# A change to a kernel

A Trainium2 kernel in raw Bass. Each change is traced through the code before it is run; then its result is given, and at the end why.

## The inputs

From the reference program:

~~~python
kernel_name = 'mk_conv_attn_hybrid_d4_conv_nchw384_r4_3f19fc'
~~~

The reference program's inputs, by name, type and shape:

~~~text
x: float32 [16, 96, 16, 16]
L0_conv_qkv_w: float32 [288, 96]
L0_conv_proj_w: float32 [96, 96]
L0_conv_proj_b: float32 [96]
L1_conv_Wq: float32 [96, 96]
L1_conv_Wk: float32 [96, 96]
L1_conv_Wv: float32 [96, 96]
L1_conv_head_w: float32 [6, 6]
L1_conv_gamma: float32 [6]
L1_conv_beta: float32 [6]
L1_conv_projW: float32 [96, 96]
L1_conv_projb: float32 [96]
L2_attn_w_attn: float32 [96, 288]
L2_attn_w_proj: float32 [96, 96]
L2_ffn_W1: float32 [384, 96]
L2_ffn_b1: float32 [384]
L2_ffn_W2: float32 [96, 384]
L2_ffn_b2: float32 [96]
L3_attn_qkv_w: float32 [288, 96]
L3_attn_qkv_b: float32 [288]
L3_attn_out_w: float32 [96, 96]
L3_attn_out_b: float32 [96]
L3_ffn_gate_w: float32 [96, 4]
L3_ffn_gate_b: float32 [4]
L3_ffn_w1: float32 [4, 96, 384]
L3_ffn_b1: float32 [4, 384]
L3_ffn_w2: float32 [4, 384, 96]
L3_ffn_b2: float32 [4, 96]
~~~

## The kernel

This version passes the check below. Parts that the changes do not touch are left out, as marked.

~~~python
import numpy as np
from contextlib import ExitStack
import concourse.bass as bass
from concourse import mybir
F32 = mybir.dt.float32
BF16 = mybir.dt.bfloat16
F32R = mybir.dt.float32r
ALU = mybir.AluOpType
ACT = mybir.ActivationFunctionType
AX = mybir.AxisListType
B, C, HH, WW = 16, 96, 16, 16
N = HH * WW
P = 128
NT = B * N // P
TPI = N // P
# ... lines 16 to 21 left out
NJ = HID // P
NG = 5
GI = B // NG
GT = GI * N
# ... lines 26 to 29 left out
START = 1
TR0 = 3
NEG = -1e30
ONE = C
# ... lines 34 to 61 left out
def hybrid_kernel(nc, x_d, w96_d, w128_d, out_d):
    ctx = ExitStack()
    with ctx:
        def sb(name, shape, dt=F32):
            return ctx.enter_context(nc.sbuf_tensor(name, shape, dt))
        sems = {}
        def sg(name):
            if name not in sems:
                sems[name] = ctx.enter_context(nc.semaphore(name))
            return sems[name]
        def own(l, what):
            return sg(f"l1_{what}" if l == 1 else f"causal_{what}")
        def upto(l, what, count):
            return own(l, what), count + (LOOP_ADDS[what] if l == 3 else 0)
        mix_d = nc.dram_tensor("l1_mix", [B, NH, N, HD], F32, kind="Internal").ap()
# ... lines 77 to 79 left out
        xc = sb("xc", [C, B * N])
        xn = sb("xn", [P, (B + 2) * N])
        tok_all = sb("tok", [P, TPI + NT, C])
        tok = tok_all[:, TPI:, :]
# ... lines 84 to 86 left out
        big = sb("big", [P, NJ * NG * GT])
# ... lines 88 to 92 left out
        chmv = sb("chmv", [P, NT, 2])
# ... lines 94 to 100 left out
        nmax = sb("nmax", [P, 2, 2, TPI])
        orec = sb("orec", [P, B + 1, TPI, NH])
        ob = sb("ob", [P, TPI, C])
# ... lines 104 to 111 stand in the diff
        ssq = sb("ssq", [P, 2, NH])
        var = sb("var", [P, 2, NH])
# ... lines 114 to 120 stand in the diff
            return w96[0:rows, a:b]
        def wb(name, rows=P):
            a, b = C128[name]
            return w128[0:rows, a:b]
        ident = wb("ident")
# ... lines 126 to 131 left out
        l0_xt = big[:, 0:NT * C].rearrange("p (t c) -> p t c", c=C)
        l0_bd = big[:, NT * C:NT * C + B * bd_w]
        l0_at = big[0:B * M, NT * C + B * bd_w:NT * C + B * bd_w + B * N]
# ... lines 135 to 140 left out
        pr2 = sb("pr2", [C, B, M, M])
        s64 = sb("s64", [C, 6, B * M])
        stft = sb("stft", [B * M, C])
# ... lines 144 to 149 stand in the diff
        NS = NE * NJ
        NB = B * N // 512
        w2hl = nc.alloc_sbuf_tensor_at("w2hl", [P, 2, NS * C], F32R, offset=big_at)
        hhl = nc.alloc_sbuf_tensor_at("hhl", [P, 4, 2, 512], F32R, offset=big_at + 2304 * 4)
        gates = big[0:C, 6400:6400 + 4096].rearrange("p (b e t) -> p b e t", b=2, e=NE)
        ytmp = big[0:C, 10496:10496 + 1024].rearrange("p (b t) -> p b t", b=2)
# ... lines 156 to 170 left out
        def _(sp):
            half = B * N // 4
            for i in range(4):
                sp.dma_start(xc[:, i * half:(i + 1) * half], x_d[:, i * half:(i + 1) * half]).then_inc(sg(f"x_loaded{i}"), 16)
            sp.dma_start(w128[:, :], w128_d).then_inc(sg("w128_loaded"), 16)
            sp.dma_start(w96[:, :], w96_d).then_inc(sg("w96_loaded"), 16)
            flat = mix_d.rearrange("i g q d -> (i g q d)").rearrange("(t p c) -> p t c", p=P, c=C)
            def stack(l, n, par):
                sp.wait_ge(*upto(l, "hi", n + 1))
                for t, (hq, hk) in enumerate(((0, 0), (0, 1), (1, 0), (1, 1))):
                    if t == 1:
                        sp.wait_ge(*upto(l, "lo", n + 1))
                    parts = hl[:, par, :, :, :].rearrange("c a h x -> c (a h) x")[:, hq:hk + 3:hk + 2 - hq, :]
                    for hh in range(2):
                        r0 = hh * 4 * HD + t * HD
# ... lines 186 to 207 stand in the diff
                for par in range(2):
                    sp.wait_ge(*upto(l, f"stacked{par}", STK * (B // 2 + 1)))
            def load_gates(t):
                sp.dma_start(gates[:, t % 2], gate_d[:, t * 512:(t + 1) * 512].unsqueeze(0).broadcast_to([C, NE, 512])).then_inc(sg(f"moe_gates{t % 2}"), 16)
            sp.wait_ge(sg("moe_gate_t"), 1)
            sp.dma_start(gate_d.rearrange("e (t k) -> (e t) k", k=P), gate_t).then_inc(sg("moe_gate_stored"), 16)
            sp.wait_ge(sg("moe_gate_stored"), 16)
            load_gates(0)
            load_gates(1)
            for t in range(NB):
                sp.wait_ge(sg("moe_sum"), NE * (t + 1))
                sp.dma_start(out_d[:, t * 512:(t + 1) * 512], xc[:, t * 512:(t + 1) * 512]).then_inc(sg("stored"), 16)
                if t + 2 < NB:
                    load_gates(t + 2)
            sp.wait_ge(sg("stored"), 16 * NB)
        @block.gpsimd
        def _(pool):
            nc.gpsimd.memset(ones[:, :], 1.0).then_inc(sg("ones_set"), 1)
            nc.gpsimd.memset(l0_bd, 0.0).then_inc(sg("bd_zeroed"), 1)
            nc.gpsimd.memset(xn[:, B * N:], 1.0).then_inc(sg("pad_set"), 1)
            pool.wait_ge(sg("pad_set"), 1)
            pool.sem_inc(sg("zeroed"), START)
            for n, t in enumerate((qh[C:P], xn[C:P, 0:B * N], xb[C:P], kh[C:P], oc[C:P], vh[:, :, :, :, :], qk[:, :, :, :, :].bitcast(F32),
                      tok_all[:, 0:TPI, :], on_all[:, 0:TPI, :])):
                pool.wait_ge(sg("zeroed"), START + n)
# ... lines 233 to 239 stand in the diff
            pool.wait_ge(sg("w128_loaded"), 16)
            nc.gpsimd.tensor_copy(identb[:, :], ident).then_inc(sg("bf_consts"), 1)
            nc.gpsimd.tensor_copy(maskb[:, :], wb("mask")).then_inc(sg("bf_consts"), 1)
            pool.wait_ge(sg("pad_set"), 1)
            def stage(l, n, par):
                pool.wait_ge(sg("pad_set"), 1)
                nc.gpsimd.tensor_copy(xb[0:C, par, :], xn[0:C, bass.ds(n * N, N)]).then_inc(own(l, "xb"), 1)
            def mix(l, n, par):
                pool.wait_ge(sg("l1_q_sb"), n + 1)
                for g in range(NH):
                    last = nc.gpsimd.tensor_tensor(qh[0:C, par, g, :], qs[:, :], wa("l1_hw", C)[:, g:g + 1].broadcast_to([C, N]), ALU.mult)
# ... lines 251 to 256 left out
            def square_sums(m):
# ... lines 258 to 264 left out
                link(nc.gpsimd.tensor_scalar(esq[:, :, :], esq[:, :, :], float(N // 2), None, ALU.mult))
                link(nc.gpsimd.tensor_tensor(esq[:, :, :], esq[:, :, :], e[:, :, :, 2], ALU.add))
                link(nc.gpsimd.tensor_tensor(esq[:, :, 0], esq[:, :, 0], esq[:, :, 1], ALU.add))
                link(nc.gpsimd.tensor_tensor(esq[:, :, 0], esq[:, :, 0], rec, ALU.mult))
                link(nc.gpsimd.tensor_tensor(esq[:, :, 0], esq[:, :, 0], rec, ALU.mult))
                nc.gpsimd.tensor_tensor(ssq[:, m % 2, :], esq[:, 0:NH, 0], esq[:, NH:, 0], ALU.add).then_inc(sg("l1_ssq"), 1)
            def scale_outputs(m):
# ... lines 272 to 274 left out
                link(nc.gpsimd.tensor_tensor(rs, rs, wb("l1_gamma"), ALU.mult))
                link(nc.gpsimd.tensor_scalar(add, rs, -1.0 / N, None, ALU.mult))
                link(nc.gpsimd.tensor_tensor(add, add, wb("l1_beta"), ALU.add))
# ... lines 278 to 290 stand in the diff
                if l == 1:
                    pool.wait_ge(sg("l0_res"), 8)
                    nc.gpsimd.memset(et[:, 3:NH], 1.0).then_inc(sg("et_set"), 1)
                for n in range(2):
                    if l != 2:
                        pool.wait_ge(sg(f"l{l}_xn"), n + 1 if l == 1 else 1)
                        stage(l, n, n)
# ... lines 298 to 301 left out
                if l == 3:
                    nc.gpsimd.tensor_copy(w2hl[:, 0, :], wb("f3_w2")).then_inc(sg("f3_w2hi"), 1)
                    pool.wait_ge(sg("f3_w2hi"), 1)
                    nc.gpsimd.tensor_tensor(w2hl[:, 1, :], wb("f3_w2"), w2hl[:, 0, :].bitcast(F32), ALU.subtract).then_inc(sg("f3_w2lo"), 1)
                if l == 1:
                    pool.wait_ge(sg("l1_v_ps"), 1)
                    stage(l, 2, 0)
                    for i in range(B):
# ... lines 310 to 337 stand in the diff
                            pool.wait_ge(*upto(l, "v_ps", i + 1))
                            stage(l, i + 2, par)
                if l == 1:
                    nc.gpsimd.tensor_copy(w1hl[:, 0, :], wa("f3_w1")).then_inc(sg("f3_whi"), 1)
                    pool.wait_ge(sg("f3_whi"), 1)
                    nc.gpsimd.tensor_tensor(w1hl[:, 1, :], wa("f3_w1"), w1hl[:, 0, :].bitcast(F32), ALU.subtract).then_inc(sg("f3_wlo"), 1)
                if l == 3:
                    pool.wait_ge(*upto(l, "et0", START + 3 * B))
                    pool.wait_ge(*upto(l, "et1", START + 3 * B))
                    pool.wait_ge(*upto(l, "added", B + 1 + START))
# ... lines 348 to 365 left out
        def _(act):
            for name in ["l1_et0", "l1_et1", "causal_et1"]:
                act.sem_inc(sg(name), START)
# ... lines 369 to 371 left out
            def norm_tail(name):
                norm_sqrt(name, P, NT)
                act.wait_ge(sg("norm_scale"), TURN[name] // 8 + 1)
                for g in range(9):
                    if g < 8:
                        t = 4 * g + 3
                        nc.scalar.activation(on[:, t, :], tok[:, t, :], ACT.Identity, bias=st[:, 6, t:t + 1],
                                             scale=st[:, 5, t:t + 1]).then_inc(sg("ln_ta"), 1)
                    if g >= 1:
                        act.wait_ge(sg("ln_t_ps"), TURN[name] + g)
                        nc.scalar.activation(xn[0:C, (g - 1) * 512:g * 512], ps[0:C, 4 + (g - 1) % 4, :], ACT.Copy).then_inc(sg("xn_copied"), 1)
            norm_sqrt("gn0", C, B)
            for g in range(8):
                act.wait_ge(sg("l0_xt_ps"), g + 1)
                nc.scalar.activation(l0_xt[:, g * 4:(g + 1) * 4, :], ps[:, 4 + g % 2, 0:4 * C].rearrange("p (t c) -> p t c", c=C),
                                     ACT.Copy).then_inc(sg("l0_xt"), 1)
            act.wait_ge(sg("l0_dve"), L0_DVE["l0_logit"])
            nc.scalar.activation(aff[:, :, :], a0[:, :, :], ACT.Exp, scale=C ** -0.5).then_inc(sg("l0_act"), 1)
            nc.scalar.activation(st[:, 5, :], st[:, 4, :], ACT.Exp, scale=-C ** -0.5).then_inc(sg("l0_act"), 1)
            act.wait_ge(sg("l0_ps"), L0_PS["l0_qkv_ps"])
            nc.scalar.activation(qkv0[:, :, :], ps[0:C, 2, 0:3 * B * M].rearrange("p (a b) -> p a b", a=3), ACT.Copy).then_inc(sg("l0_act"), 1)
            act.wait_ge(sg("l0_dve"), L0_DVE["l0_sc"])
            nc.scalar.activation(pr2[:, :, :, :], pr[:, :, :, :], ACT.Exp, scale=(C // H0) ** -0.5).then_inc(sg("l0_act"), 1)
            act.wait_ge(sg("l0_ps"), L0_PS["l0_proj_ps"])
            nc.scalar.activation(s64[:, 5, :], ps[0:C, 0, 0:B * M], ACT.Identity, bias=wa("l0_pb", C)).then_inc(sg("l0_act"), 1)
            act.wait_ge(sg("l0_ps"), L0_PS["l0_stft_ps"])
            nc.scalar.activation(stft[:, :], ps[0:B * M, 1, 0:C], ACT.Copy).then_inc(sg("l0_act"), 1)
            for g in range(8):
                act.wait_ge(sg("l0_at_ps"), g + 1)
                nc.scalar.activation(l0_at[:, g * 512:(g + 1) * 512], ps[0:B * M, 4 + g % 2, :], ACT.Copy).then_inc(sg("l0_at"), 1)
            def copy_probs(l, k, h, hh):
                w = len(blocks(l)) * P
                act.wait_ge(*upto(l, "tr", TR0 + 2 * k + hh + 1))
                nc.scalar.activation(et[:, h, 0:w], ps[:, 4 + hh, 0:w], ACT.Copy).then_inc(own(l, f"et{hh}"), 1)
# ... lines 406 to 417 left out
            def queries(l, n, par, m=0):
                act.wait_ge(*upto(l, "q_ps", n + 1))
                if l == 1:
                    if not isinstance(n, int) or n > 0:
                        act.wait_ge(sg("l1_qmix"), n)
                    nc.scalar.activation(qs[:, :], ps[0:C, 7, 0:N], ACT.Copy, scale=QS).then_inc(sg("l1_q_sb"), 1)
                    nc.scalar.activation(kh[0:C, par, :], ps[0:C, 7, N:2 * N], ACT.Copy).then_inc(sg("l1_k_sb"), 1)
                else:
                    if not isinstance(n, int) or l == 3:
                        act.wait_ge(*upto(l, f"stacked{par}", m * STK))
                    nc.scalar.activation(hl[:, par, :, 0, :], ps[0:C, 7, :].rearrange("p (a t) -> p a t", a=2), ACT.Copy).then_inc(own(l, "hi"), 1)
            def outputs_to_sbuf(l, i):
                act.wait_ge(*upto(l, "av", i + 2))
                nc.scalar.activation(ots[0:C, :, :], ps[0:C, 6, :].rearrange("p (a t) -> p a t", a=2), ACT.Copy).then_inc(own(l, "ot"), 1)
# ... lines 432 to 458 stand in the diff
                    act.wait_ge(sg("l1_var"), m + 1)
                    rs = sca[:, m % 2, 0, :]
                    nc.scalar.activation(rs, var[:, m % 2, :], ACT.Ln).then_inc(sg("l1_logs"), 1)
                    logs[0] += 1
                    act.wait_ge(sg("l1_logs"), logs[0])
                    nc.scalar.activation(rs, rs, ACT.Exp, scale=-0.5).then_inc(sg("l1_rs"), 1)
            for l in (1, 2, 3):
# ... lines 466 to 473 left out
                if l != 2:
                    queries(l, 0, 0)
                    queries(l, 1, 1)
                if l != 2:
                    exps(l, 0, 0, 0)
                def unit(j, k, i):
                    u, par = j % 3, j // 3
                    if l > 1 and u == 2:
                        outputs_by_channel(l, i - 1)
                    if l > 1 or k + 1 < 3 * B:
# ... lines 484 to 497 stand in the diff
                        copy_probs(l, k, 2 * u, 0)
                    if l == 1 or u != 0:
                        copy_probs(l, k, 2 * u + 1, 1)
                    if l == 1 and u == 1:
                        inverse_root(i)
# ... lines 503 to 509 left out
                            unit(j, it * 6 + j, it * 2 + j // 3)
                outputs_to_sbuf(l, B - 1)
# ... lines 512 to 525 stand in the diff
                        n = HID // NG
                        nc.scalar.activation(wa("f2_w1", C)[:, g * n:(g + 1) * n], wa("f2_w1", C)[:, g * n:(g + 1) * n], ACT.Sign,
                                             bias=s64[:, 1, g:g + 1]).then_inc(sg("f2_w1s"), 1)
                    for g in range(NG):
                        n = C // NG
                        v = wb("f2_w2").rearrange("p (j o) -> p j o", j=NJ)[:, :, g * n:(g + 1) * n]
                        nc.scalar.activation(v, v, ACT.Sign, bias=amax[:, 3, g:g + 1]).then_inc(sg("f2_w2s"), 1)
                    norm_tail("lnf2")
                    act.sem_inc(sg("f2_y1"), 6)
                    for step in F2_ACT:
                        g = int(step[1])
                        if step[0] == "c":
                            for b in range(2):
                                for j in range(NJ):
                                    act.wait_ge(sg("f2_y1_ps"), g * 6 + (b * NJ + j + 1))
                                    nc.scalar.activation(y1[:, j, g * GT + b * (GT // 2):g * GT + (b + 1) * (GT // 2)], ps[:, b * NJ + j, 0:GT // 2],
                                                         ACT.Copy).then_inc(sg("f2_y1"), 1)
# ... lines 543 to 545 left out
            for g in range(8):
                act.wait_ge(sg("xres_ps"), g + 1)
                nc.scalar.activation(xc[:, g * 512:(g + 1) * 512], ps[0:C, g % 4, :], ACT.Copy).then_inc(sg("xres"), 1)
            norm_tail("lnf3")
            def split_high(t):
                if t >= 2:
                    act.wait_ge(sg("moe_h_ps"), NS * (t - 1))
                nc.scalar.activation(xhl[:, t % 2, 0, :], xn[:, t * 512:(t + 1) * 512], ACT.Copy).then_inc(sg("moe_xhi"), 1)
# ... lines 554 to 559 left out
            nc.scalar.activation(gate[:, 1, :, :], gate[:, 0, :, :], ACT.Exp).then_inc(sg("f3_gexp"), 1)
# ... lines 561 to 571 left out
        def _(pe):
            for name in ["l1_tr", "causal_tr"]:
                pe.sem_inc(sg(name), TR0)
            mm = nc.tensor.matmul
            def group_sums(name):
                pe.wait_ge(sg("gn_mv"), NORM[name])
                mm(ps[0:C, 0, 0:B], wb("avg3", C), chmv[0:C, 0:B, 0], start=True, stop=True).then_inc(sg("gn_mg"), 1)
                pe.wait_ge(sg("gn_e"), NORM[name])
                mm(ps[0:C, 0, B:2 * B], wb("avg3", C), st[0:C, 1, 0:B], start=True, stop=True).then_inc(sg("gn_vg"), 1)
# ... lines 581 to 601 left out
                    last = nc.tensor.transpose(ps[:, 4 + g % 2, t * C:(t + 1) * C], xn[0:C, a:a + P], wb("ident", C)[:, 0:C])
# ... lines 603 to 625 left out
            mm(ps[0:C, 0, 0:B * M], wa("l0_p", C), s64[:, 4, :], start=True, stop=True).then_inc(sg("l0_ps"), 1)
            pe.wait_ge(sg("l0_act"), L0_ACT["l0_stf2"])
            nc.tensor.transpose(ps[0:B * M, 1, 0:C], s64[:, 5, :], wb("ident", C)[:, 0:C]).then_inc(sg("l0_ps"), 1)
# ... lines 629 to 636 left out
            for g in range(8):
# ... lines 638 to 640 left out
                mm(ps[0:C, 2 + g % 2, :], stft[:, :], l0_at[:, g * 512:(g + 1) * 512], start=True, stop=True).then_inc(sg("l0_out_ps"), 1)
# ... lines 642 to 660 left out
            def project_qk(l, n, par):
                pe.wait_ge(*upto(l, "xb", n + 1))
                if not isinstance(n, int) or n >= 2:
                    pe.wait_ge(*upto(l, "v_sb", n - 1))
                    parts_ready(l, n - 1)
                mm(ps[0:C, 7, 0:N], wa(f"l{l}_q"), xb[:, par, :], start=True, stop=True)
                mm(ps[0:C, 7, N:2 * N], wa(f"l{l}_k"), xb[:, par, :], start=True, stop=True).then_inc(own(l, "q_ps"), 1)
            def parts_ready(l, n):
                for what in ("q_sb", "k_sb") if l == 1 else ("hi", "lo"):
                    if l == 1:
                        pe.wait_ge(sg(f"l1_{what}"), n + 1)
                    else:
                        pe.wait_ge(*upto(l, what, n + 1))
            def project_v(l, n, par):
                for t in range(TPI):
                    last = mm(ps[:, 7, t * C:(t + 1) * C], xb[:, par, t * P:(t + 1) * P], wa(f"l{l}_v"), start=True, stop=True)
                last.then_inc(own(l, "v_ps"), 1)
# ... lines 678 to 682 left out
                        last = nc.tensor.transpose(ps[:, 6, a:a + C], ots[0:C, g, q * P:(q + 1) * P], wb("ident", C)[:, 0:C])
# ... lines 684 to 694 left out
            def weigh_values(l, par, g):
                for tc in range(TPI):
                    q0 = 0 if l == 1 or tc == 0 else P
                    for r in range(3):
                        last = mm(ps[32 * r:32 * (r + 1), 6, g * N + q0:(g + 1) * N], vh[:, par, tc, 3 * g + r, :],
# ... lines 700 to 707 left out
            def output_sums(m, copied):
                if 0 <= m < B:
                    pe.wait_ge(sg("l1_ot"), copied)
                    pe.wait_ge(sg("l1_ssq"), m + 1)
# ... lines 712 to 754 stand in the diff
                    pe.wait_ge(sg("l0_res"), 8)
                if l == 3:
# ... lines 757 to 763 left out
                if l != 2:
                    mm(ps[0:C, 6, :], ident[:, 0:C], xn[:, B * N:(B + 2) * N], start=True, stop=True)
                    project_qk(l, 0, 0)
# ... lines 767 to 773 left out
                def unit(j, k, i):
# ... lines 775 to 780 left out
                    if u == 0:
                        for hh in range(2):
                            pe.wait_ge(*upto(l, f"et{hh}", START + k))
                        weigh_values(l, npar, 1).then_inc(own(l, "av"), 1)
                    if l > 1 and u == 0:
                        pe.wait_ge(sg("causal_added"), i + (LOOP_ADDS["added"] if l == 3 else 0) + START)
                        project_qk(l, i + 2, par)
                    for hh in range(2):
# ... lines 789 to 792 left out
                        pe.wait_ge(*upto(l, f"et{hh}", START + k))
                        for b, (qc, tc) in enumerate(blocks(l)):
                            last = nc.tensor.transpose(ps[:, 4 + hh, b * P:(b + 1) * P], ee[:, u, hh, qc, tc * P:(tc + 1) * P], ident)
# ... lines 796 to 806 stand in the diff
                        if l == 1:
                            output_sums(i - 2, i + 1)
# ... lines 809 to 828 stand in the diff
                        else:
                            pe.wait_ge(*upto(l, "oc", i + 1))
# ... lines 831 to 840 left out
                for hh in range(2):
                    pe.wait_ge(*upto(l, f"et{hh}", START + 3 * B))
                weigh_values(l, (B - 1) % 2, 1).then_inc(own(l, "av"), 1)
                if l == 1:
                    output_sums(B - 2, B + 1)
                outputs(l, B - 1)
# ... lines 847 to 871 stand in the diff
                    project_outputs(l, B - 1)
                if l > 1:
# ... lines 874 to 876 left out
                    parts_ready(l, B + 1)
                    pe.wait_ge(*upto(l, "added", B + 1 + START))
                if l == 2:
                    pe.wait_ge(sg("f2_wsum"), 2)
                    mm(ps[0:C, 0, 0:NG], ones[0:C, 0:C], s64[:, 0, 0:NG], start=True, stop=True)
                    mm(ps[:, 1, 0:NG], ones[:, :], amax[:, 2, :], start=True, stop=True).then_inc(sg("f2_wtot"), 1)
# ... lines 883 to 948 left out
            nc.tensor.transpose(ps[:, 0, P:2 * P], gate[:, 0, :, :].rearrange("p t e -> p (t e)"), ident).then_inc(sg("moe_gate_ps"), 1)
# ... lines 950 to 956 left out
        def _(dve):
            dve.sem_inc(sg("causal_et0"), START)
            dve.sem_inc(sg("causal_added"), START)
# ... lines 960 to 989 left out
            def token_stats(tiles):
                for t in tiles:
                    last = V.bn_stats(chst[:, t, :], tok[:, t, :])
                link(last)
                for t in tiles:
                    last = V.bn_aggr(chmv[:, t, :], chst[:, t, :])
                return last
# ... lines 997 to 1014 left out
            V.tensor_scalar(stf[:, :], stf[:, :], 1.0 / (SB * SB), None, ALU.mult).then_inc(sg("l0_dve"), 1)
# ... lines 1016 to 1019 left out
            V.tensor_tensor(a0[:, :, :], lg, last_dim(st[:, 4, :], M), ALU.subtract).then_inc(sg("l0_dve"), 1)
# ... lines 1021 to 1024 left out
            V.tensor_tensor(aff[:, :, :], aff[:, :, :], last_dim(st[:, 7, :], M), ALU.mult).then_inc(sg("l0_dve"), 1)
# ... lines 1026 to 1034 left out
            V.tensor_tensor(s64[:, 2, :], ps[0:C, 3, 0:B * M], s64[:, 1, :], ALU.mult).then_inc(sg("l0_dve"), 1)
            dve.wait_ge(sg("l0_act"), L0_ACT["l0_qkv"])
            q0, k0, v0 = (qkv0[:, a, :].rearrange("p (i m) -> p i m", m=M) for a in range(3))
            V.tensor_tensor(pr[:, :, :, :], last_dim(q0, M), mid_dim(k0, 2, M), ALU.mult).then_inc(sg("l0_dve"), 1)
# ... lines 1039 to 1043 left out
            V.tensor_tensor(pr_f, sc, last_dim(s64[:, 3, :], M), ALU.subtract).then_inc(sg("l0_dve"), 1)
# ... lines 1045 to 1050 left out
            for g in range(8):
                dve.wait_ge(sg("l0_out_ps"), g + 1)
                V.tensor_tensor(xc[:, g * 512:(g + 1) * 512], ps[0:C, 2 + g % 2, :], xc[:, g * 512:(g + 1) * 512], ALU.add).then_inc(sg("l0_res"), 1)
# ... lines 1054 to 1064 left out
            def keys(l, n, par, m=0):
                if l > 1:
                    dve.wait_ge(*upto(l, "hi", n + 1))
                    if not isinstance(n, int) or l == 3:
                        dve.wait_ge(*upto(l, f"stacked{par}", m * STK))
                    V.tensor_tensor(hl[:, par, :, 1, :], ps[0:C, 7, :].rearrange("p (a t) -> p a t", a=2), hl[:, par, :, 0, :].bitcast(F32), ALU.subtract).then_inc(own(l, "lo"), 1)
            def values(l, n, par):
                dve.wait_ge(*upto(l, "v_ps", n + 1))
                if not isinstance(n, int) or n > 0:
                    dve.wait_ge(*upto(l, "av", n))
                src = ps[:, 7, 0:TPI * C].rearrange("p (t h d) -> p t h d", t=TPI, d=HD)
                V.tensor_copy(vh[:, par, :, :, 0:HD], src).then_inc(own(l, "v_sb"), 1)
            def normalise_outputs(l, i):
# ... lines 1078 to 1083 left out
                for q in range(TPI):
# ... lines 1085 to 1088 left out
                    last = V.tensor_tensor(dst.rearrange("p (h d) -> p h d", d=HD), src[:, q, :, 0:HD], last_dim(rec[:, q, :], HD), ALU.mult)
                last.then_inc(own(l, "on" if l > 1 else "added"), 1)
            def add_outputs(l, i):
                dve.wait_ge(*upto(l, "out_ps", i + 2))
                tv = tok_all[:, bass.ds(i * TPI + TPI, TPI), :]
                V.tensor_tensor(tv, ps[:, 7, 0:TPI * C].rearrange("p (t c) -> p t c", c=C), tv, ALU.add).then_inc(own(l, "added"), 1)
            def variance(m):
                if 0 <= m < B:
                    dve.wait_ge(sg("l1_ssq_ps"), m + 1)
                    if m >= 2:
                        dve.wait_ge(sg("l1_out"), m - 1)
# ... lines 1100 to 1115 stand in the diff
                    dve.wait_ge(sg("l1_xn"), B)
                    link(V.tensor_tensor(st[0:C, 7, 0:B], chmv[0:C, 0:B, 0], st[0:C, 5, 0:B], ALU.mult))
                    link(V.tensor_tensor(st[0:C, 7, 0:B], st[0:C, 7, 0:B], st[0:C, 6, 0:B], ALU.add))
                    link(V.tensor_scalar(st[0:C, 7, 0:B], st[0:C, 7, 0:B], float(N), None, ALU.mult))
# ... lines 1120 to 1122 left out
                if l != 2:
                    w = 2 if l == 1 else 3
                    V.tensor_scalar(wa(f"l{w}_q"), wa(f"l{w}_q"), QS, None, ALU.mult).then_inc(sg(f"l{w}_wq"), 1)
                    keys(l, 0, 0)
                    values(l, 0, 0)
# ... lines 1128 to 1130 left out
                def unit(j, k, i):
# ... lines 1132 to 1141 left out
                    if l > 1 and u == 0:
                        copy_probs(0)
                        keys(l, i + 2, par, it + 1)
                        copy_probs(1)
                    if l > 1 and u == 1:
                        values(l, i + 1, npar)
# ... lines 1148 to 1150 left out
                    if l == 1:
                        dve.wait_ge(sg("l1_exp"), 2 * k + 2)
                        if u == 0 and i >= 2:
                            dve.wait_ge(sg("l1_ssq"), i - 1)
                        for hh in range(2):
# ... lines 1156 to 1174 stand in the diff
                            unit(i % 2 * 3 + u, 3 * i + u, i)
                else:
# ... lines 1177 to 1179 left out
                normalise_outputs(l, B - 1)
                if l > 1:
# ... lines 1182 to 1196 stand in the diff
                    w2v = wb("f2_w2").rearrange("p (j o) -> p j o", j=NJ)
                    for j in range(NJ):
# ... lines 1199 to 1202 left out
                    V.tensor_scalar(s64[:, 1, 0:NG], ps[0:C, 0, 0:NG], -1.0 / (n1 * C), None, ALU.mult)
                    V.tensor_scalar(amax[:, 3, :], ps[:, 1, 0:NG], -1.0 / (n2 * HID), None, ALU.mult).then_inc(sg("f2_z"), 1)
                    V.memset(wa("f2_w1", C)[:, NG * n1:HID], 0.0).then_inc(sg("f2_w1z"), 1)
# ... lines 1206 to 1213 left out
                    for step in F2_DVE:
# ... lines 1215 to 1224 left out
                        elif what == "y":
                            if g == 0:
                                dve.wait_ge(sg("f2_w2s"), NG)
                            for b in range(2):
                                dve.wait_ge(sg("f2_y2_ps"), 2 * g + b + 1)
                                t0 = g * 6 + b * 3
                                V.tensor_tensor(y2[:, t0:t0 + 3, :], ps[:, 6 + b, 0:3 * C].rearrange("p (t c) -> p t c", c=C),
                                                mid_dim(wb("f2_b2"), 1, 3), ALU.add).then_inc(sg("f2_y2"), 1)
# ... lines 1233 to 1242 left out
            for t in range(2):
                dve.wait_ge(sg("moe_xhi"), t + 1)
                V.tensor_tensor(xhl[:, t, 1, :], xn[:, t * 512:(t + 1) * 512], xhl[:, t, 0, :].bitcast(F32), ALU.subtract).then_inc(sg("moe_x"), 1)
# ... lines 1246 to 1249 left out
            V.tensor_tensor(gl, gp, last_dim(st[:, 0, :], NE), ALU.subtract).then_inc(sg("f3_gl"), 1)
# ... lines 1251 to 1276 left out
            V.tensor_tensor(by_expert, ge, last_dim(st[:, 1, :], NE), ALU.mult).then_inc(sg("f3_gate"), 1)
            def split_low(t):
                dve.wait_ge(sg("moe_xhi"), t + 1)
                V.tensor_tensor(xhl[:, t % 2, 1, :], xn[:, t * 512:(t + 1) * 512], xhl[:, t % 2, 0, :].bitcast(F32), ALU.subtract).then_inc(sg("moe_x"), 1)
# ... lines 1281 to 1355 left out
~~~

## The check

Each version is built for the chip and then run in the instruction-level simulator with its race detector on. The run must end, and the outputs must be finite and agree with the reference within bounds. A version can fail by a data race, a semaphore race, a deadlock, NaN or inf, wrong values, a read of memory that it has not written, or a refusal by the build. The simulator fills memory that was never written with NaN and refuses most reads of bytes that still belong to an earlier tile.

## Change 1, to the kernel above

~~~diff
--- before.py
+++ after.py
@@ -104,8 +104,7 @@
         oc = sb("oc", [P, N])
         ee = sb("ee", [P, 3, 2, TPI, N])
         ots = sb("ots", [P, 2, N])
-        mixin = sb("mixin", [P, 2, TPI, C])
-        mixt = sb("mixt", [P, N])
+        onn = sb("onn", [P, 2, 4, C])
         w1hl = sb("w1hl", [P, 2, NE * HID], F32R)
         est = sb("est", [P, 2, TPI, NH, 6])
         esq = sb("esq", [P, TPI * NH, 2])
@@ -114,7 +113,7 @@
         eps = sb("eps", [P, 1])
         vsum = sb("vsum", [P, 2, C])
         sca = sb("sca", [P, 2, 2, NH])
-        lnr = sb("lnr", [P, TPI])
+        lnr = sb("lnr", [P, 2, 4])
         ps = ctx.enter_context(nc.psum_tensor("ps", [P, 8, 512], F32))
         def wa(name, rows=P):
             a, b = C96[name]
@@ -144,6 +143,7 @@
         xsr = big[0:C, 2048:2048 + B * P].rearrange("p (i r) -> p i r", r=P)
         et = big[:, 4096:4096 + NH * 2 * N].rearrange("p (h x) -> p h x", h=NH)
         xt = big[:, 4096:4096 + NT * C].rearrange("p (t c) -> p t c", c=C)
+        mixt = big[:, 10240:10240 + 1024].rearrange("p (a t) -> p a t", a=2)
         qh = big[:, 7168:7168 + 2 * NH * N].rearrange("p (a h t) -> p a h t", a=2, h=NH)
         y1 = big[:, :].rearrange("p (j t) -> p j t", j=NJ)
         y2 = on
@@ -186,22 +186,18 @@
                         sp.dma_start(qk[r0:r0 + HD, par, :, :, :].bitcast(F32),
                                      parts[hh * (C // 2):(hh + 1) * (C // 2)].bitcast(F32)).then_inc(own(l, f"stacked{par}"), 16)
             for m in range(B):
-                if m >= B - 4 and m < B - 2:
-                    stack(2, m - (B - 4), m % 2)
                 sp.wait_ge(sg("l1_out"), m + 1)
                 for q in range(TPI):
                     sp.dma_start(mix_d[m, :, q * P:(q + 1) * P, :].rearrange("g q d -> q g d"),
                                  on1[:, q, m + 1, :].rearrange("p (g d) -> p g d", d=HD)).then_inc(sg("l1_stored"), 16)
                 sp.wait_ge(sg("l1_stored"), 16 * TPI * (m + 1))
-                if m >= 2:
-                    sp.wait_ge(sg("l1_mt_ps"), m - 1)
-                sp.dma_start(mixin[:, m % 2, :, :], flat[:, m * TPI:(m + 1) * TPI, :]).then_inc(sg(f"l1_mixed{m % 2}"), 16)
-            for par in range(2):
-                sp.wait_ge(sg(f"l1_mixed{par}"), 16 * (B // 2))
+                sp.dma_start(tok[:, m * TPI:(m + 1) * TPI, :], flat[:, m * TPI:(m + 1) * TPI, :]).then_inc(sg(f"l1_mixed{m % 2}"), 16)
             for l in (2, 3):
-                if l == 3:
-                    stack(l, 0, 0)
-                    stack(l, 1, 1)
+                stack(l, 0, 0)
+                stack(l, 1, 1)
+                if l == 2:
+                    for par in range(2):
+                        sp.wait_ge(sg(f"l1_mixed{par}"), 16 * (B // 2))
                 with sp.Fori(0, B // 2) as it:
                     for par in range(2):
                         stack(l, it * 2 + (par + 2), par)
@@ -233,7 +229,7 @@
                 nc.gpsimd.memset(t, 0.0).then_inc(sg("zeroed"), 1)
             pool.wait_ge(sg("zeroed"), START + 9)
             for n, t in enumerate((xn[ONE:ONE + 1, :], xb[ONE:ONE + 1, :, :], oc[ONE:ONE + 1, :], vh[:, :, :, :, HD:HD + 1],
-                                   mixt[C:P, :])):
+                                   mixt[C:P, :, :])):
                 nc.gpsimd.memset(t, 1.0).then_inc(sg("ones_rows"), 1)
                 pool.wait_ge(sg("ones_rows"), n + 1)
             nc.gpsimd.memset(eps[:, :], 1e-5).then_inc(sg("eps_set"), 1)
@@ -278,13 +274,13 @@
                 nc.gpsimd.tensor_tensor(o, o, mid_dim(last_dim(rs, HD), 1, TPI), ALU.mult)
                 link(nc.gpsimd.tensor_tensor(vo, vo, last_dim(add, HD), ALU.mult))
                 nc.gpsimd.tensor_tensor(o, o, mid_dim(vo, 1, TPI), ALU.add).then_inc(sg("l1_out"), 1)
-            def normed_tokens(m):
-                pool.wait_ge(sg("l1_scale"), m + 1)
-                if m >= 1:
-                    pool.wait_ge(sg("l1_t_ps"), m)
-                for t in range(TPI):
-                    last = nc.gpsimd.tensor_scalar(ob[:, t, :], tok[:, m * TPI + t, :], chmv[:, m * TPI + t, 0:1], lnr[:, t:t + 1],
-                                                   ALU.subtract, ALU.mult)
+            def normed_tokens(g):
+                pool.wait_ge(sg("l1_scale"), g + 1)
+                if g >= 2:
+                    pool.wait_ge(sg("l1_t_ps"), g - 1)
+                for t in range(2, 4):
+                    a = g * 4 + t
+                    last = nc.gpsimd.tensor_scalar(onn[:, g % 2, t, :], tok[:, a, :], chmv[:, a, 0:1], lnr[:, g % 2, t:t + 1], ALU.subtract, ALU.mult)
                 last.then_inc(sg("l1_normed"), 1)
             for l in (1, 2, 3):
                 pool.wait_ge(sg("w96_loaded"), 16)
@@ -310,28 +306,26 @@
                         pool.wait_ge(sg("l1_s_ps"), i * 3 + 3)
                         if i + 2 < B:
                             mix(l, i + 2, i % 2)
-                        if i >= 4:
-                            normed_tokens(i - 4)
                         if i < B - 1:
                             pool.wait_ge(sg("l1_v_ps"), i + 2)
                             if i + 3 < B:
                                 stage(l, i + 3, (i + 1) % 2)
-                            else:
-                                pool.wait_ge(sg("l2_xn"), i + 4 - B)
-                                stage(2, i + 3 - B, (i + 1) % 2)
                         if i >= 2:
                             scale_outputs(i - 2)
                         if i >= 1:
                             square_sums(i - 1)
                     square_sums(B - 1)
                     scale_outputs(B - 2)
-                    normed_tokens(B - 4)
                     scale_outputs(B - 1)
-                    for m in range(B - 3, B):
-                        normed_tokens(m)
+                    for g in range(8):
+                        normed_tokens(g)
+                        if g < 2:
+                            pool.wait_ge(sg("l2_xn"), 1)
+                            pool.wait_ge(sg("l1_v_ps"), B)
+                            stage(2, g, g)
                 else:
                     if l == 2:
-                        pool.wait_ge(sg("l2_xn"), B)
+                        pool.wait_ge(sg("l2_xn"), 8)
                     with pool.Fori(0, B // 2) as it:
                         for par in range(2):
                             i = it * 2 + par
@@ -432,27 +426,29 @@
             def outputs_by_channel(l, i):
                 act.wait_ge(*upto(l, "oc_ps", i + 2))
                 nc.scalar.activation(oc[0:C, :], ps[0:C, 6, 0:N], ACT.Copy).then_inc(own(l, "oc"), 1)
-            def mixed_tokens(i):
-                m = i - 4
-                if 0 <= m < B:
-                    act.wait_ge(sg("l1_y_ps"), m + 1)
-                    nc.scalar.activation(tok[:, m * TPI:(m + 1) * TPI, :], ps[:, 7, 0:TPI * C].rearrange("p (t c) -> p t c", c=C),
-                                         ACT.Copy).then_inc(sg("l1_tok"), 1)
-                m = i - 5
-                if 0 <= m < B:
-                    act.wait_ge(sg("l1_t_ps"), m + 1)
-                    nc.scalar.activation(xn[0:C, m * N:(m + 1) * N], ps[0:C, 7, TPI * C:TPI * C + N], ACT.Copy).then_inc(sg("l2_xn"), 1)
             logs = [0]
-            def inverse_deviation(i):
-                m = i - 4
-                if 0 <= m < B:
-                    act.wait_ge(sg("l1_stats"), m + 1)
-                    if m >= 1:
-                        act.wait_ge(sg("l1_normed"), m)
-                    nc.scalar.activation(lnr[:, :], chmv[:, m * TPI:(m + 1) * TPI, 1], ACT.Ln, bias=eps[:, :]).then_inc(sg("l1_logs"), 1)
-                    logs[0] += 1
-                    act.wait_ge(sg("l1_logs"), logs[0])
-                    nc.scalar.activation(lnr[:, :], lnr[:, :], ACT.Exp, scale=-0.5).then_inc(sg("l1_scale"), 1)
+            def mixed_copy(g):
+                act.wait_ge(sg("l1_mt_ps"), g + 1)
+                if g >= 2:
+                    act.wait_ge(sg("l1_y_ps"), g - 1)
+                nc.scalar.activation(mixt[0:C, g % 2, :], ps[0:C, 4 + g % 2, :], ACT.Copy).then_inc(sg("l1_mt"), 1)
+            def mixed_tokens(g):
+                act.wait_ge(sg("l1_y_ps"), g + 1)
+                nc.scalar.activation(tok[:, g * 4:(g + 1) * 4, :], ps[:, 2 + g % 2, 0:4 * C].rearrange("p (t c) -> p t c", c=C),
+                                     ACT.Copy).then_inc(sg("l1_tok"), 1)
+            def inverse_deviation(g):
+                act.wait_ge(sg("l1_stats"), g + 1)
+                if g >= 2:
+                    act.wait_ge(sg("l1_normed"), g - 1)
+                    act.wait_ge(sg("l1_normed_v"), g - 1)
+                r = lnr[:, g % 2, :]
+                nc.scalar.activation(r, chmv[:, g * 4:(g + 1) * 4, 1], ACT.Ln, bias=eps[:, :]).then_inc(sg("l1_logs"), 1)
+                logs[0] += 1
+                act.wait_ge(sg("l1_logs"), logs[0])
+                nc.scalar.activation(r, r, ACT.Exp, scale=-0.5).then_inc(sg("l1_scale"), 1)
+            def normed_channels(g):
+                act.wait_ge(sg("l1_t_ps"), g + 1)
+                nc.scalar.activation(xn[0:C, g * 512:(g + 1) * 512], ps[0:C, g % 2, :], ACT.Copy).then_inc(sg("l2_xn"), 1)
             def inverse_root(i):
                 m = i - 2
                 if 0 <= m < B:
@@ -484,14 +480,9 @@
                         exps(l, k + 1, (j + 1) % 2, (u + 1) % 3)
                     if u == 0:
                         outputs_to_sbuf(l, i - 1)
-                    if l == 1 and u == 0:
-                        mixed_tokens(i)
                     if l == 1 and u == 1:
                         if i + 2 < B:
                             queries(l, i + 2, par)
-                        else:
-                            queries(2, i + 2 - B, par)
-                        inverse_deviation(i)
                     if l > 1 and u == 0:
                         queries(l, i + 2, par, (k - j) // 6 + 1 if isinstance(k, int) else it + 1)
                     if l == 1 or u == 1:
@@ -512,14 +503,21 @@
                 if l > 1:
                     outputs_by_channel(l, B - 1)
                 if l == 1:
-                    mixed_tokens(B)
                     inverse_root(B)
-                    inverse_deviation(B)
+                    for g in range(11):
+                        if g < 8:
+                            mixed_copy(g)
+                        if 1 <= g < 9:
+                            mixed_tokens(g - 1)
+                        if g == 2:
+                            inverse_root(B + 1)
+                        if 2 <= g < 10:
+                            inverse_deviation(g - 2)
+                        if g >= 3:
+                            normed_channels(g - 3)
+                        if g in (5, 7):
+                            queries(2, (g - 5) // 2, (g - 5) // 2)
                     exps(2, 0, 0, 0)
-                    inverse_root(B + 1)
-                    for i in range(B + 1, B + 5):
-                        mixed_tokens(i)
-                        inverse_deviation(i)
                 if l == 2:
                     act.wait_ge(sg("f2_z"), 1)
                     for g in range(NG):
@@ -712,43 +710,32 @@
                     pe.wait_ge(sg("l1_xsum"), 1)
                     mm(ps[:, 6, 4 * C:5 * C], xsr[:, m, :], wa("l1_v", C), start=True, stop=True)
                     mm(ps[:, 6, 5 * C:5 * C + NH], ones[:, :], ssq[:, m % 2, :], start=True, stop=True).then_inc(sg("l1_ssq_ps"), 1)
-            def mixed_to_channels(m):
-                if 0 <= m < B:
-                    pe.wait_ge(sg(f"l1_mixed{m % 2}"), 16 * (m // 2 + 1))
-                    for t in range(TPI):
-                        last = nc.tensor.transpose(ps[0:C, 7, TPI * C + t * P:TPI * C + (t + 1) * P], mixin[:, m % 2, t, :], ident)
-                    last.then_inc(sg("l1_mt_ps"), 1)
-            def project_mixed(m):
-                if 0 <= m < B:
-                    pe.wait_ge(sg("l1_mt"), m + 1)
-                    pe.wait_ge(sg("l1_v_sb"), min(m + 5, B))
-                    for t in range(TPI):
-                        a = (m * TPI + t) * P
-                        mm(ps[:, 7, t * C:(t + 1) * C], mixt[0:ONE + 1, t * P:(t + 1) * P], wa("l1_p", ONE + 1), start=True, stop=False)
-                        last = mm(ps[:, 7, t * C:(t + 1) * C], xc[:, a:a + P], wb("ident", C)[:, 0:C], start=False, stop=True)
-                    last.then_inc(sg("l1_y_ps"), 1)
-            def normed_back(m):
-                if 0 <= m < B:
-                    pe.wait_ge(sg("l1_normed"), m + 1)
-                    pe.wait_ge(sg("l1_v_sb"), min(m + 6, B))
-                    if m + 1 < B:
-                        pe.wait_ge(sg("l1_mt"), m + 2)
-                    for t in range(TPI):
-                        last = nc.tensor.transpose(ps[0:C, 7, TPI * C + t * P:TPI * C + (t + 1) * P], ob[:, t, :], ident)
-                    last.then_inc(sg("l1_t_ps"), 1)
-            def first_qk(n):
-                pe.wait_ge(sg("l2_wq"), 1)
-                pe.wait_ge(sg("l1_v_sb"), B - 1 + n)
-                if n == 0:
-                    parts_ready(1, B - 1)
-                else:
-                    parts_ready(2, 0)
-                project_qk(2, n, n)
-            def bank_read(i):
-                if i >= 4:
-                    pe.wait_ge(sg("l1_tok"), i - 3)
-                if i >= 5:
-                    pe.wait_ge(sg("l2_xn"), i - 4)
+            def mixed_to_channels(g):
+                for par in range(2):
+                    pe.wait_ge(sg(f"l1_mixed{par}"), 16 * (g + 1))
+                if g >= 2:
+                    pe.wait_ge(sg("l1_mt"), g - 1)
+                for t in range(4):
+                    last = nc.tensor.transpose(ps[0:C, 4 + g % 2, t * P:(t + 1) * P], tok[:, g * 4 + t, :], ident)
+                last.then_inc(sg("l1_mt_ps"), 1)
+            def project_mixed(g):
+                pe.wait_ge(sg("l1_mt"), g + 1)
+                if g >= 2:
+                    pe.wait_ge(sg("l1_tok"), g - 1)
+                for t in range(4):
+                    a = (g * 4 + t) * P
+                    y = ps[:, 2 + g % 2, t * C:(t + 1) * C]
+                    mm(y, mixt[0:ONE + 1, g % 2, t * P:(t + 1) * P], wa("l1_p", ONE + 1), start=True, stop=False)
+                    last = mm(y, xc[:, a:a + P], wb("ident", C)[:, 0:C], start=False, stop=True)
+                last.then_inc(sg("l1_y_ps"), 1)
+            def normed_back(g):
+                pe.wait_ge(sg("l1_normed"), g + 1)
+                pe.wait_ge(sg("l1_normed_v"), g + 1)
+                if g >= 2:
+                    pe.wait_ge(sg("l2_xn"), g - 1)
+                for t in range(4):
+                    last = nc.tensor.transpose(ps[0:C, g % 2, t * P:(t + 1) * P], onn[:, g % 2, t, :], ident)
+                last.then_inc(sg("l1_t_ps"), 1)
             for l in (1, 2, 3):
                 if l == 1:
                     group_sums("gn1")
@@ -796,11 +783,8 @@
                         last.then_inc(own(l, "tr"), 1)
                     if u == 0:
                         if l == 1:
-                            bank_read(i)
                             if i + 2 < B:
                                 project_qk(l, i + 2, par)
-                            else:
-                                first_qk(i + 2 - B)
                         else:
                             outputs(l, i - 1)
                     if u == 1:
@@ -809,20 +793,12 @@
                             outputs(l, i - 1)
                         if l > 1 or i + 2 < B:
                             parts_ready(l, i + 2)
-                        else:
-                            parts_ready(2, i + 2 - B)
-                        if l == 1:
-                            mixed_to_channels(i - 3)
                         if l > 1 or i + 1 < B:
                             project_v(l, i + 1, npar)
-                        else:
-                            project_v(2, 0, 0)
                         if l > 1:
                             outputs_back(l, i - 1)
                     if u == 2:
                         if l == 1:
-                            normed_back(i - 4)
-                            project_mixed(i - 3)
                             pe.wait_ge(*upto(l, "added", i + 1))
                             if i >= 2:
                                 pe.wait_ge(sg("l1_var"), i - 1)
@@ -847,25 +823,35 @@
                 if l == 1:
                     pe.wait_ge(sg("l1_exp"), 6 * B)
                     pe.wait_ge(sg("l1_max"), 3 * B)
+                    for g in range(11):
+                        if g < 8:
+                            mixed_to_channels(g)
+                        if g == 2:
+                            pe.wait_ge(sg("l1_added"), B + 1)
+                            pe.wait_ge(sg("l1_var"), B - 1)
+                            output_sums(B - 1, B + 1)
+                        if 1 <= g < 9:
+                            project_mixed(g - 1)
+                        if g >= 3:
+                            normed_back(g - 3)
+                        if g == 5:
+                            pe.wait_ge(sg("l2_wq"), 1)
+                            parts_ready(1, B - 1)
+                            pe.wait_ge(sg("l1_v_sb"), B)
+                            project_qk(2, 0, 0)
+                        if g == 6:
+                            parts_ready(2, 0)
+                            project_v(2, 0, 0)
+                        if g == 7:
+                            pe.wait_ge(sg("causal_v_sb"), 1)
+                            project_qk(2, 1, 1)
+                    pe.wait_ge(sg("l1_var"), B)
+                    mm(ps[0:C, 6, :], ident[:, 0:C], xn[:, B * N:(B + 2) * N], start=True, stop=True)
+                    pe.wait_ge(sg("l2_xn"), 8)
                     keys_ready(2, 0, 0, 0)
                     score_unit(2, 0, 0, 0, 0)
                     score_unit(2, 0, 1, 1, 1)
-                    pe.wait_ge(sg("causal_v_sb"), 1)
-                    bank_read(B)
-                    mixed_to_channels(B - 3)
-                    normed_back(B - 4)
-                    project_mixed(B - 3)
-                    pe.wait_ge(sg("l1_added"), B + 1)
-                    pe.wait_ge(sg("l1_var"), B - 1)
-                    output_sums(B - 1, B + 1)
-                    for i in range(B + 1, B + 4):
-                        bank_read(i)
-                        mixed_to_channels(i - 3)
-                        normed_back(i - 4)
-                        project_mixed(i - 3)
-                    pe.wait_ge(sg("l1_var"), B)
-                    mm(ps[0:C, 6, :], ident[:, 0:C], xn[:, B * N:(B + 2) * N], start=True, stop=True)
-                    pe.wait_ge(sg("l2_xn"), B)
+                    pe.wait_ge(sg("l2_xn"), 8)
                 if l > 1:
                     outputs_back(l, B - 1)
                     pe.wait_ge(*upto(l, "v_sb", B + 1))
@@ -1100,16 +1086,17 @@
                     V.tensor_copy(vsum[:, m % 2, :], ps[:, 6, 4 * C:5 * C])
                     V.tensor_scalar(var[:, m % 2, :], ps[:, 6, 5 * C:5 * C + NH], 1.0 / (N * N), 1e-5 - 1.0 / (N * N),
                                     ALU.mult, ALU.add).then_inc(sg("l1_var"), 1)
-            def mixed_copy(m):
-                if 0 <= m < B:
-                    dve.wait_ge(sg("l1_mt_ps"), m + 1)
-                    if m >= 1:
-                        dve.wait_ge(sg("l1_y_ps"), m)
-                    V.tensor_copy(mixt[0:C, :], ps[0:C, 7, TPI * C:TPI * C + N]).then_inc(sg("l1_mt"), 1)
-            def mixed_stats(m):
-                if 0 <= m < B:
-                    dve.wait_ge(sg("l1_tok"), m + 1)
-                    token_stats(range(m * TPI, (m + 1) * TPI)).then_inc(sg("l1_stats"), 1)
+            def mixed_stats(g):
+                dve.wait_ge(sg("l1_tok"), g + 1)
+                token_stats(range(g * 4, g * 4 + 4)).then_inc(sg("l1_stats"), 1)
+            def normed_tokens(g):
+                dve.wait_ge(sg("l1_scale"), g + 1)
+                if g >= 2:
+                    dve.wait_ge(sg("l1_t_ps"), g - 1)
+                for t in range(2):
+                    a = g * 4 + t
+                    last = V.tensor_scalar(onn[:, g % 2, t, :], tok[:, a, :], chmv[:, a, 0:1], lnr[:, g % 2, t:t + 1], ALU.subtract, ALU.mult)
+                last.then_inc(sg("l1_normed_v"), 1)
             for l in (1, 2, 3):
                 if l == 1:
                     group_norm("gn1")
@@ -1156,19 +1143,11 @@
                             for q in range(TPI):
                                 last = V.bn_stats(est[:, par, q, 2 * u + hh, :], ee[:, u, hh, q, :])
                         last.then_inc(sg("l1_est"), 1)
-                        if u == 0:
-                            mixed_stats(i - 4)
                     if l == 1 and u == 1:
                         normalise_outputs(l, i - 1)
                         variance(i - 2)
-                        if i + 2 >= B:
-                            keys(2, i + 2 - B, par)
                         if i + 1 < B:
                             values(l, i + 1, npar)
-                        else:
-                            dve.wait_ge(sg("l1_av"), B)
-                            values(2, 0, 0)
-                        mixed_copy(i - 3)
                 if l == 1:
                     for i in range(B):
                         for u in range(3):
@@ -1182,15 +1161,21 @@
                     add_outputs(l, B - 1)
                 if l == 1:
                     variance(B - 2)
-                    mixed_copy(B - 3)
-                    mixed_stats(B - 4)
+                    for g in range(10):
+                        if 1 <= g < 9:
+                            mixed_stats(g - 1)
+                        if g == 2:
+                            variance(B - 1)
+                        if g >= 2:
+                            normed_tokens(g - 2)
+                        if g in (5, 7):
+                            keys(2, (g - 5) // 2, (g - 5) // 2)
+                        if g == 6:
+                            values(2, 0, 0)
                     maxima(2, 0, 0)
                     maxima(2, 1, 1)
-                    variance(B - 1)
-                    for i in range(B + 1, B + 4):
-                        mixed_copy(i - 3)
-                        mixed_stats(i - 4)
-                dve.wait_ge(*upto(l, "added", B + 1 + (0 if l == 1 else START)))
+                else:
+                    dve.wait_ge(*upto(l, "added", B + 1 + START))
                 if l == 2:
                     n1, n2 = HID // NG, C // NG
                     V.tensor_reduce(out=s64[:, 0, 0:NG], in_=wa("f2_w1", C)[:, 0:NG * n1].rearrange("p (g o) -> p g o", g=NG), axis=AX.X, op=ALU.add).then_inc(sg("f2_wsum"), 1)
~~~

### Trace

1. Hunks in order.
 - SBUF: `mixin` and the old `mixt` go, `onn [P,2,4,C]` comes, and `lnr` becomes `[P,2,4]`. `mixt` becomes `big[:, 10240:11264]`.
 - SP: the wait `l1_mt_ps >= m - 1` goes. The mixed load now lands in `tok[:, m*TPI:...]` on `l1_mixed{m % 2}`. Both `stack(2, ...)` calls move after the loop.
 - Pool: the ones memset covers the new `mixt`. `normed_tokens(g)` does tiles 2 and 3 of a group of four and runs after the loop. `stage(2, g, g)` follows for g < 2.
 - ACT: `mixed_copy`, `mixed_tokens`, `inverse_deviation`, `normed_channels` and `queries(2, ...)` run in a loop of 11 trips.
 - PE: `mixed_to_channels` uses banks 4/5, `project_mixed` banks 2/3, `normed_back` banks 0/1. First q, k and v of layer 2 stay in bank 7.
 - DVE: `mixed_stats`, half of `normed_tokens`, `keys`, `values` and `variance(B - 1)` run in a loop of 10 trips.

2. Does the new `mixt` overlap a live view? With NH*HD = 96 and the six head slots of the code, `qh` spans 7168 to 7168 + 3072 = 10240. `mixt` ends at 11264. `big` holds 3 * 5 * 768 = 11520 words. `et` ends at 7168 and `xsr` at 4096. Layer 3's `gates` and `ytmp` come much later. The exact end of `l0_at` depends on `bd_w`, which is left out, but `l0_at` has only B*M rows and the early memset touches rows 96 and up. Row 96 is set to 1.0 by the memset and ACT writes rows 0:96, so `mixt[0:ONE + 1]` is written before `project_mixed`.

3. Space: `mixin` (1536 B) and `mixt` (1024 B) go; `onn` adds 3072 B and `lnr` 24 B. Growth is about 0.5 KiB, with no full total available.

4. Are the PE's new banks free? Before the tail, PE waits for `l1_exp` 6*B, `l1_max` 3*B and both `et` counts START + 3*B, which covers the readers of the score banks and of banks 4/5. Within the tail, bank 4 + g%2 waits `l1_mt >= g - 1`, bank 2 + g%2 waits `l1_tok >= g - 1`, and bank g%2 waits `l2_xn >= g - 1`. For g = 2 each means trip 0 has been read. Before `keys_ready(2, ...)`, `l2_xn >= 8` covers banks 0/1. ACT's reads of banks 2/3 precede its last `l2_xn`. These close.

5. Bank 7 and bank 6. `project_qk(2, 0, 0)` at g = 5 waits `l1_v_sb >= B`. `project_v(2, 0, 0)` at g = 6 waits `parts_ready(2, 0)`, and `project_qk(2, 1, 1)` at g = 7 waits `causal_v_sb >= 1`. Bank 6 gets `output_sums(B - 1, B + 1)` after `l1_added >= B + 1` and `l1_var >= B - 1`, and the filler matmul after `l1_var >= B`. Closed.

6. Does the tail deadlock? PE g = 0 needs images 0 and 1. PE g = 2 needs images 4 and 5, then `l1_ssq` B, which Pool gives before `scale_outputs(B - 1)`. DVE g = 2 runs `mixed_stats(1)`, which needs ACT's `mixed_tokens(1)`, then `variance(B - 1)`. ACT's `inverse_root(B + 1)` follows its `mixed_tokens(1)` and gives Pool the last scale. That gives `l1_out` 16, which PE's tail needs only at g = 7. Pool then runs `normed_tokens(0)`, with `l1_scale` 1 from ACT g = 2, and PE g = 3 can run `normed_back(0)`.

7. Middle trips. Pool waits `l2_xn >= 1` (ACT g = 3, after PE g = 3) and stages image 0. One group is 512 columns, so images 0 and 1 are both covered. At g = 5 PE projects, ACT makes `hi`, and DVE makes `lo` after `normed_tokens(3)`, whose `l1_scale` 4 comes from ACT g = 5 ahead of `queries`. At g = 6 PE waits for both. Last trip: PE g = 10 does `normed_back(7)` and ACT g = 10 `normed_channels(7)`. SP's loop waits only on `l1_out` and its own stores. No cycle appears.

8. `onn` and `lnr`: Pool writes tiles 2 and 3, DVE 0 and 1. PE waits for `l1_normed` and `l1_normed_v`. Rewriting slot g%2 waits `l1_t_ps >= g - 1`. `lnr` rewriting waits for both consumers. `values(2, 0, 0)` no longer has its explicit `l1_av` wait. Its `causal_v_ps` wait is met by a later matmul than every layer-1 read of `vh`, and the Trainium skill states that MATMULs complete in program order.

9. Removed SP wait. Formerly the load of image m >= 2 came after `sp.wait_ge(sg("l1_mt_ps"), m - 1)`. That transpose had itself waited for load m - 2, so only one load per parity semaphore was in flight. Now SP does: load 0 adding 16 to `l1_mixed0`; wait `l1_out` 2; stores; wait `l1_stored` 64; load 1 on `l1_mixed1`; wait `l1_out` 3; stores; wait `l1_stored` 96; load 2 adding 16 to `l1_mixed0`. Does any of these imply that load 0 finished? `l1_stored` counts only stores into `mix_d`. `l1_out` comes from Pool's `scale_outputs`, and no printed wait in that path reads `l1_mixed0`. The first reader is PE's tail.

10. Could the queue order close it? The Trainium skill's DMA page says that completion is not FIFO per issuing engine, and that with two DMAs in flight on one semaphore a wait for the first's count can be filled by the second's engine completions. It asks for one semaphore per in-flight slot.

11. At the waiter: `mixed_to_channels(0)` does `pe.wait_ge(sg(f"l1_mixed{par}"), 16 * (g + 1))`, so `l1_mixed0 >= 16`. Loads 0, 2, 4 and onward each add 16 with nothing ordering them. The 16 can be load 2's while load 0 is still writing `tok[:, 0:2, :]`, which the transpose reads. The same holds at 32 (loads 0, 2, 4) up to 112. Only g = 7, at 128, is a full total. SP's own waits of 16 * (B // 2) are totals, too late for PE. Other multi-DMA semaphores such as `stored` are waited only at the total, so they do not excuse this.

12. Weighing: banks, slots, counts and the tail's order close. The unordered loads on `l1_mixed0` and `l1_mixed1`, read at intermediate counts, do not. In a usual schedule load 0 lands long before load 2, so values would be right. A detector that asks whether different increments can meet the wait should report it as a semaphore race, with the data race on `tok` as its consequence. The remaining doubt is whether the detector orders DMAs of one queue. Forecast: a semaphore race on `l1_mixed0`.

Verdict before the run: it fails with a semaphore race (chance of passing: 27 in 100).

### Result

The version passed the check.

## Why change 1 passed

A near version failed with a data race:

~~~text
RaceCondition: Single-core race (core 0)
READ(tok) without proper synchronization with prior op WRITE(tok) which is DVE instruction #1329, but this READ is only synchronized with DVE instructions through #1328.
Prior Instruction I-8406 : DVE TensorTensor wait:S[causal_out_ps]>=34 out=[dt.float32@tok_set+3072:[[3264, 128], [1, 192]]] in=[dt.float32@ps_set+3584:[[4096, 128], [1, 192]], dt.float32@tok_set+3072:[[3264, 128], [1, 192]]] op=AluOpType.add  update:S[causal_added]++1
Current Instruction I-8437 : DVE BNStats out=[dt.float32@chst_set+180:[[192, 128], [1, 6]]] in=[dt.float32@tok_set+3072:[[3264, 128], [1, 96]]] 
~~~

From that version to this one:

~~~diff
--- before.py
+++ after.py
@@ -1175,4 +1175,6 @@
                     maxima(2, 0, 0)
                     maxima(2, 1, 1)
+                else:
+                    dve.wait_ge(*upto(l, "added", B + 1 + START))
                 if l == 2:
                     n1, n2 = HID // NG, C // NG
~~~

The easiest place to break was the last `added` wait on DVE. The change moves it under `else`, so layer 1 drops it and layers 2 and 3 keep `dve.wait_ge(*upto(l, "added", B + 1 + START))`.

In those layers `add_outputs(l, B - 1)` ends with a `tensor_tensor` into `tok_all` tiles 32 and 33, which are `tok` tiles 30 and 31. `token_stats` later reads `tok` on the same engine. The near version lacks only the two `else` lines. Its message names I-8406, writing at element 3072 = 32 * 96, and I-8437, a BNStats reading that address into `chst` at 180 = 30 * 6, tile 30. The wait on `causal_out_ps` of 34 fits layer 3 (likely).

The deciding rule is in the Trainium skill's VectorE page and agrees with the message: queue order does not make a same-engine read-after-write safe; a semaphore does.

The `tok` loads hold too. Before load m + 1, SP waits for the full `16 * TPI * (m + 2)` of `l1_stored`. Those stores follow load m on SP's queue and have 128 partitions outermost, so they use all 16 engines. By the DMA page each engine's increment lands only after all its earlier writes, so load m has landed.

On a chip. No chip run of this version is shown, and a pass in the simulator leaves that open.

The trace in hindsight. Step 9 went wrong. It asked whether anything implied that load 0 had finished and answered that `l1_stored` "counts only stores". It assumed that a store's completion says nothing about an earlier load. The line `sp.wait_ge(sg("l1_stored"), 16 * TPI * (m + 1))`, the 128-partition store shape and the strongly ordered increment show the opposite before any run: load 0 and its 16 increments are complete before load 1 is issued, and so before load 2. Steps 10 and 11 then applied the shared-semaphore warning to two loads that are never in flight together, and step 12 built the forecast on it. Step 11's remark that other multi-DMA semaphores are waited only at the total is also false: SP waits on `l1_stored` at `16 * TPI * (m + 1)` in every trip, and ACT and DVE wait on the `stacked` semaphores at `m * STK`.

Step 1 also left out the last lines of the DVE tail hunk, where the `added` wait moves under `else`. No later step visited it, though this is the line whose absence the near version's run punishes.

To carry over. When successive DMAs share a semaphore, check whether a full-count wait on a later DMA that uses all 16 engines already proves the earlier one landed. When a wait moves into a branch, check for each layer the same-engine read that it guards.
